# A change to a kernel

A Trainium2 kernel in raw Bass. Each change is traced through the code before it is run; then its result is given, and at the end why.

## The inputs

From the reference program:

~~~python
kernel_name = 'mk_gnn_preln_d4_gnn_r32_3c4fb7'
~~~

The reference program's inputs, by name, type and shape:

~~~text
x: float32 [3125, 64]
src: int32 [100000]
dst: int32 [100000]
edge_attr_3: float32 [100000, 3]
edge_weight: float32 [100000]
L0_gnn_W1p: float32 [128, 64]
L0_gnn_b1p: float32 [128]
L0_gnn_W1n: float32 [128, 64]
L0_gnn_b1n: float32 [128]
L0_gnn_W2p: float32 [64, 128]
L0_gnn_b2p: float32 [64]
L0_gnn_W2n: float32 [64, 128]
L0_gnn_b2n: float32 [64]
L2_gnn_W: float32 [64, 64]
L2_gnn_b: float32 [64]
L3_gnn_Wd1: float32 [3, 64]
L3_gnn_bd1: float32 [64]
L3_gnn_g1: float32 [64]
L3_gnn_b1: float32 [64]
L3_gnn_Wd2: float32 [64, 64]
L3_gnn_bd2: float32 [64]
L3_gnn_g2: float32 [64]
L3_gnn_b2: float32 [64]
L3_gnn_W1: float32 [64, 64]
L3_gnn_W2: float32 [64, 64]
L3_gnn_W3: float32 [64, 64]
~~~

## The kernel

This version passes the check below. Parts that the changes do not touch are left out, as marked.

~~~python
import concourse.bass as bass
from concourse import mybir
from contextlib import ExitStack
N_NODES, D = 3125, 64
NP, NT = 125, 25
N_EDGES = 100000
GROUP, CPG = 512, 4
BATCH = 2 * GROUP
NB = -(-N_EDGES // BATCH)
NB += NB % 2
EP = NB * BATCH
HALF = EP // 2
EC = EP // 128
TURNS = NB // 2
FREE = 2
# ... lines 16 to 21 stand in the diff
POS = {0: 0, 1: 1, 5: 2, 6: 3, 2: 0, 3: 1, 4: 2}
KIND = {0: 0, 1: 0, 5: 0, 6: 0, 2: 1, 3: 1, 4: 1}
EPS = 1e-5
def gnn_kernel(nc, x, src_seq, src_half, src_cols, dst_cols, dst_pad, dst_prev, w_seq, w_rows, attr, W1pT, b1p, W1nT, b1n,
               W2pT, b2p, W2nT, b2n, L2WT, L2b, Wd1, bd1, g1, b1, Wd2, bd2, g2, b2, W1, W2, W3, out):
    f32, i32, u8 = mybir.dt.float32, mybir.dt.int32, mybir.dt.uint8
    bf16, f8 = mybir.dt.bfloat16, mybir.dt.float8e4
    ALU, ACT, AX = mybir.AluOpType, mybir.ActivationFunctionType, mybir.AxisListType
    with ExitStack() as ctx:
        def sb(name, shape, dt=f32):
            return ctx.enter_context(nc.sbuf_tensor(name, shape, dt))
        def sem(name):
            return ctx.enter_context(nc.semaphore(name))
        def dram(name, shape, dt=f32):
            return nc.dram_tensor(name, shape, dt, kind="Internal").ap()
        T128 = dram("table128", (N_NODES, 128))
        T128A = dram("table128a", (N_NODES, 128))
        T64 = dram("table64", (N_NODES, D))
        W1T = dram("w1_table", (N_NODES, D))
# ... lines 41 to 44 left out
        STARTS = dram("w1_at_starts", (EP + N_NODES, D))
        KEEP = dram("keep_flags", (EP,), u8)
# ... lines 47 to 52 left out
        xs = sb("xs", [128, NT, D])
        h = sb("h", [128, NT, D])
        acc = sb("acc", [128, NT, D])
        sq = sb("sq", [128, NT, D])
        tab = sb("tab", [128, NT, 128])
        rows = sb("rows", [128, NT * 128])
        nid = sb("nid", [128, NT])
        nid_i = sb("nid_i", [128, NT], i32)
# ... lines 61 to 63 left out
        dinv1 = sb("dinv1", [128, NT])
# ... lines 65 to 102 left out
        keep = sb("keep", [128, 2, BATCH], u8)
        wq = sb("wq", [128, EC, 2])
        idx = sb("idx", [128, 2, 8], i32)
        Z = sb("Z", [128, NT * NCOL // 4])
        R_COLS = 2 * 8 * 128 * 2 + 2 * BATCH + 10 * GROUP
        Rg = sb("Rg", [128, R_COLS])
        region, top = [Z], [0]
# ... lines 110 to 113 left out
        def retyped(a, dt):
            return a.bitcast(dt)
        cur_i = retyped(carve(EC), i32)
        prev_i = retyped(carve(EC), i32)
        wr = carve(EC)
        keepf = carve(EC)
        keep8 = retyped(carve(EC // 4), u8)
        wpn = carve(3 * EC).rearrange("p (q e) -> p q e", q=3)
        sc = carve(3 * EC).rearrange("p (q e) -> p q e", q=3)
        qrows = carve(4 * EC).rearrange("p (e q) -> p e q", q=4)
        blast = carve(EC)
        junk = carve(EC)
        brow = carve(EC)
        brow_i = retyped(carve(EC)[0:1, :], i32)
        srcf, dstf, tpart, base_bc = (carve(EC) for _ in range(4))
        base_i, scr = retyped(carve(EC), i32), carve(EC)
        scr_base = tpart[0:1, :]
        src_ci = retyped(base_bc, i32)
        dst_ci = retyped(scr, i32)
        setup_top = top[0]
        blkrows = retyped(Z[:, 4 * EC + EC // 4:4 * EC + EC // 4 + NT * 128], i32).rearrange("p (t e) -> p t e", t=NT)
# ... lines 135 to 141 left out
        region[0], top[0] = Rg, 0
        G = carve(2 * 8 * 128).rearrange("p (h k w) -> p h k w", h=2, k=8)
        O = carve(2 * 8 * 128)
        SC = carve(2 * BATCH).rearrange("p (h e) -> p h e", h=2)
# ... lines 146 to 149 left out
        zT = G.rearrange("p h k w -> p (h k w)")[:, 0:1000].rearrange("p (h e) -> p h e", h=2)
        h1T = G.rearrange("p h k w -> p (h k w)")[:, 1000:2000].rearrange("p (h e) -> p h e", h=2)
        cnt8 = retyped(Z[:], u8).rearrange("p (t n) -> p t n", t=NT)
        cntf = retyped(Z[:], f8).rearrange("p (t n) -> p t n", t=NT)
        cols200 = sb("cols200", [128, NT * WIN], bf16)
        cols_i = sb("cols_i", [128, NT * WIN], i32)
        srow = sb("srow", [128, EC])
        qcol = sb("qcol", [128, EC])
        win_base = sb("win_base", [1, EC], i32)
        hot_p = sb("hot_p", [128, CPB[0], NP], bf16)
        hot_q = sb("hot_q", [128, CPB[0], NT * WIN], bf16)
        chk = sb("chk", [128, 10])
        chk1 = sb("chk1", [128, 1])
        span = sb("span", [1, 1])
        flag_f = sb("flag_f", [1, 1])
# ... lines 165 to 176 stand in the diff
        Dw = carve(2 * 8 * D).rearrange("p (h c u w) -> p h c u w", h=2, u=2, c=CPG)
        dT = carve(2 * GROUP).rearrange("p (h e) -> p h e", h=2)
        hold, lg, dm, lm, rr, ee, ev = (carve(GROUP) for _ in range(7))
        nbig = carve(2 * GROUP).rearrange("p (h e) -> p h e", h=2)
# ... lines 181 to 184 left out
        rows192 = Z[:, 0:NT * 192]
        arow = sb("arow", [128, 192])
        assert max(setup_top, top[0]) <= NT * NCOL // 4
        PS = ctx.enter_context(nc.psum_tensor("PS", [128, 8, 512], f32))
        def banks(a, n):
            return PS[:, a:a + n, :].rearrange("p b e -> p (b e)")
        loaded = sem("loaded")
        consts = sem("consts")
# ... lines 193 to 209 left out
        tab_ready = [sem(f"tab_ready_{k}") for k in ("main", "general")]
        tab_w = [sem(f"tab_w_{k}") for k in ("main", "general")]
        node_rows = [sem(f"node_rows_{k}") for k in ("main", "general")]
# ... lines 213 to 219 left out
        fin_w = sem("fin_w")
# ... lines 221 to 228 left out
        keep_in = [[sem(f"keep_in_{k}{i}") for i in range(2)] for k in ("main", "general")]
        idx_in = [[sem(f"idx_in_{k}{i}") for i in range(2)] for k in ("main", "general")]
# ... lines 231 to 233 left out
        counted = sem("counted")
        cnt_zero = sem("cnt_zero")
        cnt_prep = sem("cnt_prep")
        checked = sem("checked")
        chk_sum = sem("chk_sum")
# ... lines 239 to 246 stand in the diff
        chain_general = sem("chain_general")
        carry0 = [sem(f"carry0_{k}") for k in ("main", "general")]
        weighted = sem("weighted")
        transposed = [sem(f"transposed_{k}") for k in ("main", "general")]
        scanned = [sem(f"scanned_{k}") for k in ("main", "general")]
        back = [sem(f"back_{k}") for k in ("main", "general")]
        evac = [sem(f"evac_{k}") for k in ("main", "general")]
        out_done = [[sem(f"out_done_{k}{i}") for i in range(2)] for k in ("main", "general")]
# ... lines 255 to 276 left out
        def ready(b):
            return b + 1 + FREE
        def freed(b):
            return b + 1
        WIDTH = [128, 128, D, D, D, D, 128]
        TABLE = [T128, T128, T64, T64, T64, T64, T128]
# ... lines 283 to 288 left out
        def rows_of(p):
            w = 192 if p == 6 else WIDTH[p]
            return (rows192 if p == 6 else rows)[0:NP, 0:NT * w].rearrange("p (t w) -> p t w", t=NT)
        def flat(a):
            return a[0:NP].rearrange("p t d -> p (t d)")
        def bc(a, n):
            return a.unsqueeze(2).to_broadcast([a.shape[0], a.shape[1], n])
        def encoder_parts(p, n):
            if p not in (1, 5):
                return [(None, None)] * 2
            T = n + (TURNS if p == 5 else 0)
# ... lines 300 to 302 left out
        encoder_tail = [(None, (1, NB - 2)), ((1, NB - 1), None), (None, (1, NB - 1))]
# ... lines 304 to 310 left out
            return PS[0:NP, (4, 6, 5)[k // 2], (k % 2) * 256:(k % 2) * 256 + NT * WIN]
        def t_slot(p, s):
            return PS[:, 0:2, :] if p < 2 else PS[:, 2 * s:2 * s + 2, :]
        def u_slot(p, s):
# ... lines 315 to 322 stand in the diff
            def load(dst, src):
                sp.dma_start(dst, src).then_inc(loaded, 16)
            load(cur_i, dst_pad.rearrange("(p e) -> p e", p=128))
            load(prev_i, dst_prev.rearrange("(p e) -> p e", p=128))
            load(wr, w_rows)
            with nc.allow_non_contiguous_dma(reason="one dst per block of 128 edges"):
                load(brow_i, dst_pad.rearrange("(o j k) -> o j k", o=1, k=128)[:, :, 127])
# ... lines 330 to 336 stand in the diff
            load(Wcat[64:128, :], W1nT)
            load(W2cat[:, 0:64], W2pT)
            load(W2cat[:, 64:128], W2nT)
            load(bias1[:], b1p.unsqueeze(1))
            load(bias1n[:], b1n.unsqueeze(1))
            load(b2bc[:, 0, :], b2p.partition_broadcast(128))
            load(b2bc[:, 1, :], b2n.partition_broadcast(128))
            load(LWT[:], L2WT)
            load(Lb[:], L2b.partition_broadcast(128))
            load(W123[:, 0:64], W1)
            load(W123[:, 64:128], W2)
            load(W123[:, 128:192], W3)
            load(Wd1r[:], Wd1)
            for u in range(2):
                q = slice(64 * u, 64 * u + 64)
                load(Wd2b[q, q], Wd2)
                load(bdc[q, 0:1], bd1.unsqueeze(1))
                load(bdc[q, 1:2], bd2.unsqueeze(1))
                load(gcol[q, 0:1], g1.unsqueeze(1))
                load(gcol[q, 1:2], g2.unsqueeze(1))
            load(midn[:], dst_pad[HALF:HALF + 1].partition_broadcast(128))
            for u in range(2):
                q = slice(64 * u, 64 * u + 64)
# ... lines 360 to 371 left out
            zc = EC * D // 16
            for k in range(16):
                sp.dma_start(zf[:, k * zc:(k + 1) * zc], rows[:, 0:zc]).then_inc(zeroed, 16)
# ... lines 375 to 379 left out
            sp.dma_start(WC, Wd1r[:]).then_inc(dwdma, 16)
            sp.wait_ge(dwdma, 96)
            sp.dma_start(Wd1b[0:3, 0:64], WC).then_inc(dwdma, 16)
            sp.dma_start(Wd1b[3:6, 64:128], WC).then_inc(dwdma, 16)
# ... lines 384 to 393 stand in the diff
                def batch_loads(n, s, first):
                    b = n * 2 + s
                    if not first:
                        sp.wait_ge(gathered[p][s], n * 128)
                        sp.nop(nofuse=True)
                    sp.dma_start(idx[:, s, :], table[bass.ds(b, 1)].rearrange("o p k -> (o p) k")).then_inc(idx_in[kd][s], 16)
                    if p < 6:
                        sp.wait_ge(scanned[kd], freed(b0 + b))
                        sp.nop(nofuse=True)
                        sp.dma_start(keep[:, s, :], KEEP[bass.ds(b * BATCH, BATCH)].partition_broadcast(128)
                                     ).then_inc(keep_in[kd][s], 16)
                    else:
                        sp.wait_ge(transposed[kd], freed(b0 + b))
# ... lines 407 to 414 left out
                        for u in range(2):
                            sp.dma_start(keep[64 * u:64 * u + 64, s, 0:GROUP],
                                         KEEP[bass.ds(b * GROUP + u * HALF, GROUP)].partition_broadcast(64)
                                         ).then_inc(keep_in[kd][s], 16)
# ... lines 419 to 434 left out
            with sp.If(sp.value_load(flag[0:1, 0:1], min_val=0, max_val=1) != 0):
                for p in (2, 3, 4):
                    pass_loads(p)
            pass_loads(5)
            pass_loads(6)
            for s in range(2):
# ... lines 441 to 462 stand in the diff
                nc.gpsimd.indirect_dma_start(blkrows[0:NP, t, :], None, blocks,
                                             bass.IndirectOffsetOnAxis(blk_i[0:NP, t:t + 1], 0)).then_inc(blk_rows, 16)
            pool.wait_ge(last_ready, 1)
            pool.wait_ge(q_w, 16)
# ... lines 467 to 469 left out
            def pass_gathers(p):
                w, kd, pos = WIDTH[p], KIND[p], POS[p]
                ring = G6 if p == 6 else G
                pool.wait_ge(tab_w[kd], 16 * (pos + 1) + (32 if p == 6 else 0))
                if p == 6:
                    pool.wait_ge(zeroed, 16 * 16)
                    for t in range(NT):
                        nc.gpsimd.indirect_dma_start(STARTS, bass.IndirectOffsetOnAxis(start_i[0:NP, t:t + 1], 0),
                                                     acc[0:NP, t, :], None).then_inc(starts_w, 16)
                    nc.gpsimd.indirect_dma_start(midw[:, 64:128], None, W1T,
                                                 bass.IndirectOffsetOnAxis(midn[:], 0)).then_inc(mid_r, 16)
                pool.nop(nofuse=True)
                with pool.Fori(0, TURNS) as n:
                    for s in range(2):
                        pool.wait_ge(idx_in[kd][s], n * 16 + 16 * (TURNS * pos + 1))
                        pool.nop(nofuse=True)
                        pool.wait_ge(transposed[kd], n * 2 + freed(NB * pos + s))
                        pool.nop(nofuse=True)
                        for k in range(8):
                            to = (k % CPG) * 2 + k // CPG if p == 6 else k
                            table = T128A if p == 6 and k < CPG else TABLE[p]
# ... lines 491 to 493 left out
                for s in range(2):
                    pool.wait_ge(out_done[kd][s], 16 * (TURNS * (pos + 1) + 1))
# ... lines 496 to 499 left out
                dst_rows = rows_of(p)
                for t in range(NT):
                    nc.gpsimd.indirect_dma_start(dst_rows[:, t, :], None, STATES[p],
                                                 bass.IndirectOffsetOnAxis(end_i[0:NP, t:t + 1], 0)
                                                 ).then_inc(node_rows[kd], 16)
# ... lines 505 to 507 left out
            with pool.If(pool.value_load(flag[0:1, 0:1], min_val=0, max_val=1) != 0):
# ... lines 509 to 513 left out
        def _(pe):
            pe.wait_ge(tails, 1)
            nc.tensor.matmul(PS[:, 0, :], ones_row[:], brow[0:1, 0:512], start=True, stop=True)
            nc.tensor.matmul(PS[:, 1, 0:EC - 512], ones_row[:], brow[0:1, 512:EC], start=True, stop=True).then_inc(tails_t, 1)
            nc.tensor.matmul(PS[:, 6, :], ones_row[:], scr_base[:, 0:512], start=True, stop=True)
            nc.tensor.matmul(PS[:, 7, 0:EC - 512], ones_row[:], scr_base[:, 512:EC], start=True, stop=True)
            pe.wait_ge(consts, 3)
# ... lines 521 to 527 left out
            def forward(p, b, s, gather_count):
                w, kd = WIDTH[p], KIND[p]
# ... lines 530 to 532 left out
                pe.wait_ge(scanned[kd], ready(b - 1) if p < 2 else freed(b))
                pe.nop(nofuse=True)
                T = t_slot(p, s)
                for k in range(8):
                    u, c = k // CPG, k % CPG
                    last = nc.tensor.transpose(T[0:w, u, :].rearrange("p (q c) -> p q c", c=CPG)[:, :, c],
                                               G[:, s, k, 0:w], ident[:])
                last.then_inc(transposed[kd], 1)
            def backward(p, b, s):
                w, kd = WIDTH[p], KIND[p]
                pe.wait_ge(scanned[kd], ready(b))
                pe.wait_ge(evac[kd], ready(b - 1) if p < 2 else freed(b))
                pe.nop(nofuse=True)
                for k in range(8):
                    u, c = k // CPG, k % CPG
                    i = SC[0:w, s, u * GROUP:(u + 1) * GROUP].rearrange("p (q c) -> p q c", c=CPG)[:, :, c]
                    last = nc.tensor.transpose(u_slot(p, s)[:, k * w:(k + 1) * w], i, ident[0:w, 0:w])
                last.then_inc(back[kd], 1)
            def count_chunks(p, b):
                pe.wait_ge(hot, b + 1)
                pe.nop(nofuse=True)
                for k in range(CPB[p]):
                    last = nc.tensor.matmul(count_slot(k), hot_p[:, k, :], hot_q[:, k, :], start=True, stop=True)
                last.then_inc(paired, 1)
            def encode_p(layer, j):
# ... lines 558 to 565 left out
                if layer == 1 and isinstance(j, int) and j == NB - 1:
# ... lines 567 to 570 left out
            def encode_q(layer, j):
                pe.wait_ge(sq_ready[layer], j + 1)
                before = (1, j - 1) if layer == 0 else (0, j + 2)
                if layer == 1 and isinstance(j, int) and j == NB - 1:
# ... lines 575 to 578 left out
            def project(k, zw, src, rhs):
                pe.wait_ge(z_ready, k + 1)
                def turn(g):
                    t0, m = groups[g]
                    G0 = NG * k + g
                    for t in range(m):
                        last = nc.tensor.transpose(PS[0:zw, G0 % 2, t * NP:(t + 1) * NP], src[0:NP, t0 + t, 0:zw],
                                                   ident[0:NP, 0:NP])
                    last.then_inc(z_tr, 1)
                turn(0)
                for g, (t0, m) in enumerate(groups):
                    G0 = NG * k + g
                    if g + 1 < NG:
                        turn(g + 1)
                    pe.wait_ge(z_sb, G0 + 1)
                    lhs = zT[:, G0 % 2, :]
                    if k == 0:
# ... lines 596 to 600 left out
                        lhs = h1T[:, G0 % 2, :]
# ... lines 602 to 604 left out
                    for t in range(m):
                        bank, col = (4 + 2 * (G0 % 2) + t // 2, (t % 2) * ow)
                        last = nc.tensor.matmul(PS[0:NP, bank, col:col + ow], lhs[0:rhs.shape[0], t * NP:(t + 1) * NP],
                                                rhs, start=True, stop=True)
                    last.then_inc(mm_done, 1)
            def edge_pass(p):
                b0 = NB * POS[p]
                def turn(n):
                    for s, (P, Q) in enumerate(encoder_parts(p, n)):
# ... lines 614 to 625 left out
            project(0, 128, rows_of(0), W2cat[:])
            edge_pass(1)
            pe.wait_ge(chk_sum, 1)
            nc.tensor.matmul(PS[0:1, 6, 0:1], chk1[0:NP, :], ones_col[0:NP, :], start=True, stop=True).then_inc(chk_tot, 1)
            pe.wait_ge(flag_ready, 1)
# ... lines 631 to 653 stand in the diff
                    edge_pass(p)
            edge_pass(5)
            for P, Q in encoder_tail:
                if P:
# ... lines 658 to 662 left out
            b0 = NB * POS[6]
            pe.wait_ge(mid_r, 16)
            nc.tensor.matmul(PS[:, 7, 0:1], midw, ident[:, 0:1], start=True, stop=True).then_inc(mid_t, 1)
            def forward6(b, i, s, turn):
# ... lines 667 to 680 left out
                for u, part in ((0, slice(0, 64)), (1, slice(192, 256))):
                    for c in range(CPG):
                        cols = PS[64 * u:64 * u + 64, 2 + s, :].rearrange("p (q c) -> p q c", c=CPG)[:, :, c]
                        last = nc.tensor.matmul(cols, Gs[:, c, part], ident[:], start=False, stop=(c == CPG - 1),
                                                skip_group_check=True)
                last.then_inc(transposed[0], 1)
            def backward6(b, s):
                pe.wait_ge(sums_ready, b + 1 - b0)
                pe.wait_ge(evac[0], ready(b - 1))
                for q, t in enumerate((mx[:, s, 1:GROUP + 1], ss[:, s, :], nn[:, s, :])):
                    for c in range(CPG):
                        last = nc.tensor.transpose(PS[:, 4 + q, c * 128:(c + 1) * 128],
                                                   t.rearrange("p (q c) -> p q c", c=CPG)[:, :, c], ident[:])
                last.then_inc(back[0], 1)
# ... lines 695 to 700 left out
            forward6(b0 + NB - 1, NB - 1, 1, TURNS - 1)
            backward6(b0 + NB - 2, 0)
            backward6(b0 + NB - 1, 1)
        @block.scalar
        def _(act):
            def std(k, src, dst, got, done, bias):
                act.wait_ge(got, k)
                nc.scalar.activation(dst, src, ACT.Sqrt, bias=bias, scale=1.0).then_inc(done, 1)
            std(1, q4n[0:NP, :, 0:3], sdegs[0:NP], deg_ready, deg_sd, 0.0)
            std(1, var[0:NP], sd[0:NP], ln_var, ln_sd, eps[0:NP])
            def store(p, b, s, turn):
                w, kd = WIDTH[p], KIND[p]
                act.wait_ge(back[kd], ready(b))
                act.wait_ge(out_done[kd][s], turn * 16 + 16 * (TURNS * POS[p] + 1))
                o = O[:, s * 1024:s * 1024 + 8 * w]
                nc.scalar.copy(o, u_slot(p, s)[:, 0:8 * w]).then_inc(evac[kd], 1)
                act.wait_ge(evac[kd], ready(b))
                dst = seq_rows(STATES[p], w)[bass.ds(turn * 2 + s, 1)].rearrange("o p u e -> (o p) u e")
                act.dma_start(dst, o.rearrange("p (u e) -> p u e", u=2)).then_inc(out_done[kd][s], 16)
# ... lines 720 to 722 left out
            def encode_q1(layer, j):
                act.wait_ge(v_ready[layer], j + 1)
                nc.scalar.activation(lnv, PS[:, 7, :], ACT.Ln, bias=eps[:], scale=1.0).then_inc(ln_done[layer], 1)
                act.wait_ge(ln_done[layer], j + 1)
                nc.scalar.activation(rsd, lnv, ACT.Exp, scale=-0.5).then_inc(sd_ready[layer], 1)
            def encode_q2(layer, j):
# ... lines 729 to 731 left out
                nc.scalar.activation((d1, d2)[layer], yn, ACT.Gelu, bias=bcol[:, layer:layer + 1],
# ... lines 733 to 736 left out
            def take(k, zw):
                for g, (t0, m) in enumerate(groups):
                    G0 = NG * k + g
# ... lines 740 to 742 left out
                    nc.scalar.copy(zT[0:zw, G0 % 2, 0:m * NP], PS[0:zw, G0 % 2, 0:m * NP]).then_inc(z_sb, 1)
                    if k == 0:
                        act.wait_ge(h1_mm, g + 1)
                        nc.scalar.activation(h1T[:, G0 % 2, 0:m * NP], PS[:, 2 + g % 2, 0:m * NP], ACT.Relu,
                                             bias=bias1[:], scale=1.0).then_inc(h1_sb, 1)
# ... lines 748 to 753 left out
            nc.scalar.memzero(Z[:]).then_inc(cnt_zero, 1)
            def edge_pass(p):
                b0 = NB * POS[p]
                def turn(n):
                    for s, (P, Q) in enumerate(encoder_parts(p, n)):
# ... lines 759 to 766 left out
            edge_pass(0)
            take(0, 128)
            act.wait_ge(dwprep, 3)
            act.wait_ge(dwdma, 128)
# ... lines 771 to 796 stand in the diff
            std(3, var[0:NP], sd[0:NP], ln_var, ln_sd, eps[0:NP])
            edge_pass(5)
            for P, Q in encoder_tail:
                if P:
# ... lines 801 to 807 left out
            b0 = NB * POS[6]
            def reset_term(turn, s):
                act.wait_ge(keep_in[0][s], turn * 32 + (16 * TURNS * POS[6] + 32))
                nc.scalar.activation(nbig[:, s, :], keep[:, s, 0:GROUP], ACT.Identity,
                                     bias=bigcol[:], scale=BIG).then_inc(nbig_ready, 1)
# ... lines 813 to 817 left out
            def store6(b, i, s, turn):
                act.wait_ge(back[0], ready(b))
                act.wait_ge(out_done[0][s], turn * 16 + 16 * (TURNS * POS[6] + 1))
                o = O6[:, s * 1536:(s + 1) * 1536].rearrange("p (u c q w) -> p q c u w", u=2, c=CPG, q=3)
                for q in range(3):
                    last = nc.scalar.copy(o[:, q], PS[:, 4 + q, :].rearrange("p (c u w) -> p c u w", c=CPG, u=2))
                last.then_inc(evac[0], 1)
                act.wait_ge(evac[0], ready(b))
# ... lines 826 to 837 left out
            exps(NB - 1)
            store6(b0 + NB - 2, NB - 2, 0, TURNS - 1)
            store6(b0 + NB - 1, NB - 1, 1, TURNS - 1)
            act.wait_ge(z_ready, 4)
            nc.scalar.activation(flat(h), flat(h), ACT.Exp).then_inc(z_sb, 1)
            nc.scalar.activation(flat(acc), flat(acc), ACT.Exp).then_inc(z_sb, 1)
            for s in range(2):
                act.wait_ge(out_done[0][s], 16 * (TURNS * 4 + 1))
            act.wait_ge(d_w, 16 * (NB + 1))
        @block.vector
        def _(dve):
            v = nc.vector
            steps = [0]
            def link(ins):
                steps[0] += 1
                ins.then_inc(chain, 1)
                dve.wait_ge(chain, steps[0])
            TT, TS, STT = v.tensor_tensor, v.tensor_scalar, v.scalar_tensor_tensor
            v.memset(Wd2b[:], 0.0)
            v.memset(zrow[:], 0.0)
            v.memset(rows[:], 0.0).then_inc(inited, 1)
# ... lines 859 to 863 left out
            v.memset(dm15[:], 1.0 - CMAX)
# ... lines 865 to 877 left out
            link(TS(wq[:, :, 1], wq[:, :, 0], -1.0, 0.0, ALU.mult, ALU.max))
            link(TS(wq[:, :, 0], wq[:, :, 0], 0.0, None, ALU.max))
# ... lines 880 to 882 left out
            TS(wpn[:, 0, :], wr, 0.0, None, ALU.max)
            link(TS(wpn[:, 1, :], wr, -1.0, 0.0, ALU.mult, ALU.max))
            for q in range(3):
                link(v.tensor_tensor_scan(sc[:, q, :], keepf, wpn[:, q, :], 0.0, ALU.mult, ALU.add))
            link(v.tensor_reduce(kmin[:], keepf, AX.X, ALU.min))
            link(v.tensor_copy(T3[:], sc[:, :, EC - 1]))
            link(TS(K3[:], T3[:], 0.0, kmin[:], ALU.mult, ALU.add))
            link(v.memset(crow[:], 0.0))
            dve.wait_ge(consts, 2)
            v.tensor_copy(nid[:], nid_i[:]).then_inc(tails, 1)
# ... lines 893 to 900 left out
            link(v.tensor_copy(blast, banks(0, 2)[:, 0:EC]))
            for t in range(NT):
                link(TS(junk[0:NP, :], blast[0:NP, :], nid[0:NP, t:t + 1], None, ALU.is_le, ALU.add,
                        accum_out=nt_a[0:NP, t:t + 1]))
            v.tensor_copy(blk_i[0:NP], nt_a[0:NP]).then_inc(blk_ready, 1)
            dve.wait_ge(blk_rows, 16 * NT)
            blkf = tab[0:NP]
            link(TT(blkf, blkrows[0:NP], bc(nid[0:NP], 128), ALU.is_le))
            link(v.tensor_reduce(nt_b[0:NP], blkf, AX.X, ALU.add))
            link(STT(endn[0:NP], nt_a[0:NP], 128.0, nt_b[0:NP], ALU.mult, ALU.add))
            link(TS(nt_a[0:NP], endn[0:NP], -1.0, 0.0, ALU.add, ALU.max))
# ... lines 912 to 914 left out
            link(TT(q4n[0:NP, :, 0:3], q4n[0:NP, :, 0:3], bc(valid[0:NP], 3), ALU.mult))
            link(v.tensor_copy(cnt[0:NP], q4n[0:NP, :, 2]))
            link(TS(nt_b[0:NP], endn[0:NP], -1.0 - EP, None, ALU.add))
            link(TT(nt_b[0:NP], nt_b[0:NP], valid[0:NP], ALU.mult))
            link(TS(nt_b[0:NP], nt_b[0:NP], float(EP), None, ALU.add))
            link(v.tensor_copy(end_i[0:NP], nt_b[0:NP]))
            link(TS(nt_a[0:NP], nid[0:NP], float(EP), None, ALU.add))
            link(TT(nt_b[0:NP], endn[0:NP], cnt[0:NP], ALU.subtract))
            link(TT(nt_b[0:NP], nt_b[0:NP], nt_a[0:NP], ALU.subtract))
# ... lines 924 to 926 left out
            link(TS(q4n[0:NP, :, 0:2], q4n[0:NP, :, 0:2], 1.0, None, ALU.add))
            link(TS(degs[0:NP], q4n[0:NP, :, 0:2], 0.0, None, ALU.is_gt))
            link(v.tensor_scalar_max(q4n[0:NP, :, 0:2], q4n[0:NP, :, 0:2], 1e-30))
            v.tensor_scalar_max(q4n[0:NP, :, 2], q4n[0:NP, :, 2], 1.0).then_inc(deg_ready, 1)
            dve.wait_ge(deg_sd, 1)
# ... lines 932 to 937 stand in the diff
            link(TS(nt_a[0:NP], endn[0:NP], float(HALF), None, ALU.is_gt))
            link(TT(gates[0:NP], gates[0:NP], nt_a[0:NP], ALU.mult))
            TS(Wcat[64:128, :], Wcat[64:128, :], -1.0, None, ALU.mult)
            TS(nident[:], ident[:], -1.0, None, ALU.mult)
            TT(bias1[:], bias1[:], bias1n[:], ALU.subtract)
            link(TT(b2d[:], b2bc[:, 0, :], b2bc[:, 1, :], ALU.subtract))
            link(v.tensor_reduce(wm[0:3], Wd1r[:], AX.X, ALU.add))
            link(TS(wm[0:3], wm[0:3], 1.0 / D, None, ALU.mult))
            TS(Wd1r[:], Wd1r[:], wm[0:3], None, ALU.subtract).then_inc(dwprep, 1)
            dve.wait_ge(dwprep, 1)
            for u in range(2):
                q = slice(64 * u, 64 * u + 64)
                link(v.tensor_reduce(wm[q], Wd2b[q, q], AX.X, ALU.add))
                link(TS(wm[q], wm[q], 1.0 / D, None, ALU.mult))
                link(TS(Wd2b[q, q], Wd2b[q, q], wm[q], None, ALU.subtract))
            TT(Cm[:], ident[:], Vm[:], ALU.subtract).then_inc(dwprep, 1)
            dve.wait_ge(dwpe, 1)
            v.tensor_copy(bdcc[:], PS[:, 4, 0:2]).then_inc(dwprep, 1)
            def layernorm(k):
                X, Hn, Sq = xs[0:NP], h[0:NP], sq[0:NP]
                link(v.tensor_reduce(mean[0:NP], X, AX.X, ALU.add))
                link(TS(mean[0:NP], mean[0:NP], 1.0 / D, None, ALU.mult))
                link(TT(Hn, X, bc(mean[0:NP], D), ALU.subtract))
                link(TT(Sq, Hn, Hn, ALU.mult))
                link(v.tensor_reduce(var[0:NP], Sq, AX.X, ALU.add))
                TS(var[0:NP], var[0:NP], 1.0 / D, None, ALU.mult).then_inc(ln_var, 1)
                dve.wait_ge(ln_sd, k)
                link(v.reciprocal(sd[0:NP], sd[0:NP]))
                link(TT(Hn, Hn, bc(sd[0:NP], D), ALU.mult))
                link(TS(Hn, Hn, 0.0, None, ALU.max))
            def wide(a):
                return a.rearrange("p t (q d) -> p t q d", q=2)
# ... lines 970 to 983 stand in the diff
            link(TT(scr[0:1, :], brow[0:1, :], base_bc[0:1, :], ALU.subtract))
            link(v.tensor_reduce(span[:], scr[0:1, :], AX.X, ALU.max))
            TS(span[:], span[:], float(WIN - 1), None, ALU.is_gt).then_inc(cnt_prep, 1)
            v.engine_nop().then_inc(scanned[0], FREE)
            v.engine_nop().then_inc(scanned[1], FREE)
            v.engine_nop().then_inc(back[0], FREE)
            v.engine_nop().then_inc(back[1], FREE)
# ... lines 991 to 995 left out
            v.engine_nop().then_inc(counted, FREE)
            v.engine_nop().then_inc(inited, 1)
            def hot_rows(p, c):
                for k in range(CPB[p]):
                    TS(hot_p[:, k, :], cols200[:, 0:NP], srow[:, bass.ds(c + k, 1)], None, ALU.is_equal)
                    last = TS(hot_q[:, k, :], cols200[:], qcol[:, bass.ds(c + k, 1)], None, ALU.is_equal)
                last.then_inc(hot, 1)
            def add_counts(p, b, c, firsts):
                dve.wait_ge(paired, b + 1)
                for k in range(CPB[p]):
                    window = cnt8[0:NP, :, bass.ds(firsts[k], WIN)]
                    dve.wait_ge(counted, ready(c + (k - 1)))
                    TT(window, window, count_slot(k).rearrange("p (t j) -> p t j", j=WIN), ALU.add).then_inc(counted, 1)
            def edge_pass(p):
                w, kd = WIDTH[p], KIND[p]
                b0 = NB * POS[p]
                v.memset(SC[:, 1, BATCH - 1:BATCH], 0.0).then_inc(carry0[kd], 1)
                dve.wait_ge(carry0[kd], POS[p] + 1)
                def turn(n):
                    for s, (P, Q) in enumerate(encoder_parts(p, n)):
                        b = n * 2 + (b0 + s)
                        if p < 2:
                            dve.wait_ge(gathered[p][s], n * 128 + 128)
                            g = G[:, s].rearrange("p k (q d) -> p (k q) d", q=2)
                            ww = wq[:, bass.ds(n * 16 + 8 * s, 8), :].rearrange("p k q -> p (k q)")
                            TT(g, g, bc(ww, D), ALU.mult).then_inc(weighted, 1)
                            chunk = n * (2 * CPB[p]) + (s * CPB[p] + p * NB * CPB[0])
                            hot_rows(p, chunk)
                            firsts = [dve.value_load(win_base[0:1, bass.ds(chunk + k, 1)], min_val=0, max_val=N_NODES)
                                      for k in range(CPB[p])]
                        dve.wait_ge(keep_in[kd][s], n * 16 + 16 * (TURNS * POS[p] + 1))
                        dve.wait_ge(transposed[kd], ready(b))
                        dve.wait_ge(back[kd], freed(b))
                        dve.wait_ge(scanned[kd], ready(b - 1))
                        v.tensor_tensor_scan(SC[0:w, s, :], keep[0:w, s, :],
                                             t_slot(p, s).rearrange("p b e -> p (b e)")[0:w, :],
                                             SC[0:w, 1 - s, BATCH - 1:BATCH],
                                             ALU.mult, ALU.max if p == 5 else ALU.add).then_inc(scanned[kd], 1)
# ... lines 1034 to 1037 left out
            def encode(P, Q):
                if P:
# ... lines 1040 to 1043 left out
                    TS(yc[layer], PS[:, 5, :], bdcc[:, layer:layer + 1], None, ALU.add).then_inc(yc_ready[layer], 1)
# ... lines 1045 to 1053 left out
            R = rows_of(0)
            link(TT(R, R, tab[0:NP], ALU.add))
            link(TT(R[:, :, 0:64], R[:, :, 0:64], bc(dinv2[0:NP, :, 0], D), ALU.mult))
            TT(R[:, :, 64:128], R[:, :, 64:128], bc(dinv2[0:NP, :, 1], D), ALU.mult).then_inc(z_ready, 1)
            for g, (t0, m) in enumerate(groups):
                dve.wait_ge(mm_done, g + 1)
                for t in range(m):
                    o = PS[0:NP, 4 + 2 * (g % 2) + t // 2, (t % 2) * 128:(t % 2) * 128 + 128]
                    last = TT(tab[0:NP, t0 + t, :].rearrange("p (q d) -> p q d", q=2),
                              o.rearrange("p (q d) -> p q d", q=2), bc(dinv2[0:NP, t0 + t, :], D), ALU.mult)
                last.then_inc(mm_read, 1)
# ... lines 1065 to 1070 stand in the diff
            link(TT(R[:, :, 0:64], R[:, :, 0:64], bc(dinv2[0:NP, :, 0], D), ALU.mult))
            link(TT(R[:, :, 64:128], R[:, :, 64:128], bc(dinv2[0:NP, :, 1], D), ALU.mult))
# ... lines 1073 to 1079 stand in the diff
            v.tensor_copy(flag[:], flag_f[:]).then_inc(flag_ready, 1)
            layernorm(2)
            link(v.tensor_copy(acc[0:NP], h[0:NP]))
            link(TT(tab[0:NP, :, 0:64], h[0:NP], bc(dinv1[0:NP], D), ALU.mult))
            dve.wait_ge(flag_ready, 1)
            general = dve.value_load(flag[0:1, 0:1], min_val=0, max_val=1)
            with dve.If(general == 0):
                fast = [0]
                def step(ins):
# ... lines 1089 to 1112 stand in the diff
                    slow[0] += 1
                    ins.then_inc(chain_general, 1)
                    dve.wait_ge(chain_general, slow[0])
                v.engine_nop().then_inc(tab_ready[1], 1)
                for p in (2, 3, 4):
                    edge_pass(p)
                    node_rows_in(p)
                    R = rows_of(p)
                    step(TT(R, R, bc(dinv1[0:NP], D), ALU.mult))
                    step(TT(acc[0:NP], acc[0:NP], R, ALU.add))
                    if p < 4:
                        TT(tab[0:NP, :, 0:64], R, bc(dinv1[0:NP], D), ALU.mult).then_inc(tab_ready[1], 1)
            link(STT(xs[0:NP], acc[0:NP], 0.25, xs[0:NP], ALU.mult, ALU.add))
            layernorm(3)
            v.tensor_copy(tab[0:NP, :, 0:64], h[0:NP]).then_inc(tab_ready[0], 1)
# ... lines 1128 to 1131 left out
            TT(h[0:NP], h[0:NP], rows_of(5), ALU.add).then_inc(z_ready, 1)
            for g, (t0, m) in enumerate(groups):
                G0 = NG + g
                dve.wait_ge(mm_done, G0 + 1)
                for t in range(m):
                    o = PS[0:NP, 4 + 2 * (G0 % 2) + t // 2, (t % 2) * 64:(t % 2) * 64 + 64]
                    last = TT(xs[0:NP, t0 + t, :], xs[0:NP, t0 + t, :], o, ALU.add)
                last.then_inc(mm_read, 1)
            dve.wait_ge(mm_read, 2 * NG)
            link(TT(xs[0:NP], xs[0:NP], Lb[0:NP].unsqueeze(1).to_broadcast([NP, NT, D]), ALU.add))
            layernorm(4)
            v.engine_nop().then_inc(z_ready, 1)
            for g, (t0, m) in enumerate(groups):
                G0 = 2 * NG + g
                dve.wait_ge(mm_done, G0 + 1)
                for t in range(m):
                    o = PS[0:NP, 4 + 2 * (G0 % 2) + t // 2, (t % 2) * 192:(t % 2) * 192 + 192]
                    v.tensor_copy(acc[0:NP, t0 + t, :], o[:, 0:64])
                    v.tensor_copy(rows_of(0)[:, t0 + t, 0:64], o[:, 128:192])
                    v.tensor_copy(rows_of(0)[:, t0 + t, 64:128], o[:, 64:128])
                    last = v.tensor_copy(tab[0:NP, t0 + t, :], o[:, 64:192])
                last.then_inc(mm_read, 1)
            dve.wait_ge(mm_read, 3 * NG)
# ... lines 1155 to 1163 left out
            b0 = NB * POS[6]
            with dve.Fori(0, TURNS) as n:
                for s in range(2):
# ... lines 1167 to 1169 left out
                    dve.wait_ge(transposed[0], ready(i + b0))
# ... lines 1171 to 1174 left out
                    dve.wait_ge(back[0], freed(i + b0))
# ... lines 1176 to 1181 left out
                    dve.wait_ge(m_ready, ready(i))
                    TT(dm, mx[:, s, 0:GROUP], mx[:, s, 1:GROUP + 1], ALU.subtract).then_inc(dm0_ready, 1)
                    dve.wait_ge(dm0_ready, i + 1)
                    TT(dm, dm, nbig[:, s, :], ALU.add).then_inc(dm_ready, 1)
                    TT(lm, lg, mx[:, s, 1:GROUP + 1], ALU.subtract).then_inc(lm_ready, 1)
# ... lines 1187 to 1194 left out
            R = rows_of(6)
            mB, sB, nB = R[:, :, 0:64], R[:, :, 64:128], R[:, :, 128:192]
            A = arow[0:NP].unsqueeze(1).to_broadcast([NP, NT, 192])
            H, C, Q = h[0:NP], acc[0:NP], sq[0:NP]
            link(TS(nt_a[0:NP], gates[0:NP], -1.0, BIG, ALU.add, ALU.mult))
            link(TT(C, A[:, :, 0:64], bc(gates[0:NP], D), ALU.mult))
            link(TT(C, C, bc(nt_a[0:NP], D), ALU.add))
            link(TT(Q, mB, C, ALU.max))
            link(TT(H, mB, Q, ALU.subtract))
            TT(C, C, Q, ALU.subtract).then_inc(z_ready, 2)
            dve.wait_ge(z_sb, 3 * NG + 2)
            link(TT(sB, sB, H, ALU.mult))
            link(TT(nB, nB, H, ALU.mult))
# ... lines 1208 to 1213 left out
            TT(xs[0:NP], xs[0:NP], nB, ALU.add).then_inc(fin_ready, 1)
# ... lines 1215 to 1221 left out
def kernel(**inputs):
# ... lines 1223 to 1225 left out
    def padded(a, fill):
        return np.concatenate([a, np.full((EP - N_EDGES,) + a.shape[1:], fill, a.dtype)])
    src = padded(np.asarray(inputs['src']), 0)
    dst = padded(np.asarray(inputs['dst']), N_NODES)
    w = padded(np.asarray(inputs['edge_weight']), 0)
    att = padded(np.asarray(inputs['edge_attr_3']), 0)
    def in_batches(a):
        return a.reshape(NB, 2, 128, CPG).transpose(0, 2, 1, 3).reshape(NB, 128, 8)
# ... lines 1234 to 1258 left out
~~~

## The check

Each version is built for the chip and then run in the instruction-level simulator with its race detector on. The run must end, and the outputs must be finite and agree with the reference within bounds. A version can fail by a data race, a semaphore race, a deadlock, NaN or inf, wrong values, a read of memory that it has not written, or a refusal by the build. The simulator fills memory that was never written with NaN and refuses most reads of bytes that still belong to an earlier tile.

## Change 1, to the kernel above

~~~diff
--- before.py
+++ after.py
@@ -16,6 +16,7 @@
 BIG = 1.0e30
 ROUND = 12582912.0
 WIN, CMAX = 8, 16
+ACT_CHECKS = 7
 COUNT_SCALE = 512.0
 NCOL = 3136
 CPB = (4, 4)
@@ -165,12 +166,10 @@
         flag = sb("flag", [1, 1], i32)
         ones_col = sb("ones_col", [128, 1])
         dm15 = sb("dm15", [128, 1])
-        I2 = sb("I2", [128, D])
-        chk_junk = retyped(G.rearrange("p h k w -> p (h k w)"), u8)[:, 0:NT * NCOL // 10]
-        hm = retyped(sq[:].rearrange("p t d -> p (t d)"), bf16).rearrange("p (t w) -> p t w", t=NT)
-        lw = retyped(h[:].rearrange("p t d -> p (t d)")[:, 0:NT * D // 2], bf16).rearrange("p (t w) -> p t w", t=NT)
-        YH = rows[:, 0:N_NODES]
-        YL = Rg[0:64, 0:N_NODES]
+        dinv1s = sb("dinv1s", [128, NT])
+        chk_junk = retyped(O[:], u8)[:, 0:NT * NCOL // 10]
+        chk_junk2 = retyped(SC.rearrange("p h e -> p (h e)"), u8)[:, 0:NT * NCOL // 10]
+        parts = [retyped(a[:, 0:NT * 96], bf16).rearrange("p (t w) -> p t w", t=NT) for a in (rows, Rg)]
         region[0], top[0] = Z, 0
         G6 = carve(2 * 8 * 128).rearrange("p (h k w) -> p h k w", h=2, k=8)
         O6 = carve(2 * 8 * 192)
@@ -239,8 +238,6 @@
         chk_tot = sem("chk_tot")
         flag_ready = sem("flag_ready")
         split = sem("split")
-        y_mm = sem("y_mm")
-        y_sb = sem("y_sb")
         r_mm = sem("r_mm")
         r_read = sem("r_read")
         chain_fast = sem("chain_fast")
@@ -315,8 +312,11 @@
             return banks(2, 2) if p < 2 else PS[:, 4 + 2 * s, :]
         groups = [(4 * g, min(4, NT - 4 * g)) for g in range(-(-NT // 4))]
         NG = len(groups)
-        node_cols = [(c, min(512, N_NODES - c)) for c in range(0, N_NODES, 512)]
-        node_groups8 = [(t, min(8, NT - t)) for t in range(0, NT, 8)]
+        def counts_piece(k):
+            n = NT * NCOL // 10
+            return retyped(Z[0:NP], u8)[:, k * n:(k + 1) * n]
+        def round_slot(r, g):
+            return banks(2 * ((NG * r + g) % 4), 2).rearrange("p (t w) -> p t w", t=4)
         block = ctx.enter_context(nc.Block())
         @block.sync
         def _(sp):
@@ -330,7 +330,7 @@
                 load(win_base[:], dst_pad.rearrange("(o j k) -> o j k", o=1, k=128)[:, :, 0])
             load(src_ci, src_cols)
             load(dst_ci, dst_cols)
-            load(xs[0:NP], x.rearrange("(p t) d -> p t d", p=NP))
+            load(xs[0:NP], x.rearrange("(t p) d -> p t d", p=NP))
             load(junk, w_seq)
             sp.wait_ge(inited, 1)
             load(Wcat[0:64, :], W1pT)
@@ -384,10 +384,10 @@
             def pass_loads(p):
                 w, kd = WIDTH[p], KIND[p]
                 sp.wait_ge(tab_ready[kd], POS[p] + 1)
-                sp.dma_start(TABLE[p].rearrange("(p t) w -> p t w", p=NP), tab[0:NP, :, 0:w]).then_inc(tab_w[kd], 16)
+                sp.dma_start(TABLE[p].rearrange("(t p) w -> p t w", p=NP), tab[0:NP, :, 0:w]).then_inc(tab_w[kd], 16)
                 if p == 6:
-                    sp.dma_start(T128A.rearrange("(p t) w -> p t w", p=NP), rows_of(0)).then_inc(tab_w[kd], 16)
-                    sp.dma_start(W1T.rearrange("(p t) w -> p t w", p=NP), acc[0:NP]).then_inc(tab_w[kd], 16)
+                    sp.dma_start(T128A.rearrange("(t p) w -> p t w", p=NP), rows_of(0)).then_inc(tab_w[kd], 16)
+                    sp.dma_start(W1T.rearrange("(t p) w -> p t w", p=NP), acc[0:NP]).then_inc(tab_w[kd], 16)
                     sp.wait_ge(starts_w, 16 * NT)
                 table = src_half if p == 6 else src_seq
                 b0 = NB * POS[p]
@@ -441,22 +441,16 @@
                 sp.wait_ge(out_done[0][s], 16 * (4 * TURNS + 1))
             sp.dma_start(arow[0:NP, :], S192[HALF - 1].partition_broadcast(NP)).then_inc(arow_r, 16)
             sp.wait_ge(fin_ready, 1)
-            sp.dma_start(out.rearrange("(p t) d -> p t d", p=NP), xs[0:NP]).then_inc(fin_w, 16)
+            sp.dma_start(out.rearrange("(t p) d -> p t d", p=NP), xs[0:NP]).then_inc(fin_w, 16)
             sp.wait_ge(fin_w, 16)
         @block.gpsimd
         def _(pool):
             nc.gpsimd.memset(ident[:], 0.0).then_inc(consts, 1)
-            nc.gpsimd.iota(nid_i[:], pattern=[[1, NT]], base=0, channel_multiplier=NT).then_inc(consts, 1)
+            nc.gpsimd.iota(nid_i[:], pattern=[[NP, NT]], base=0, channel_multiplier=1).then_inc(consts, 1)
             pool.wait_ge(consts, 2)
             nc.gpsimd.affine_select(out=ident[:], in_=ident[:], compare_op=ALU.not_equal, fill=1.0, base=0,
                                     pattern=[[-1, 128]], channel_multiplier=1).then_inc(consts, 1)
             nc.gpsimd.iota(cols_i[:], pattern=[[1, NT * WIN]], base=0, channel_multiplier=0).then_inc(consts, 1)
-            nc.gpsimd.memset(I2[:], 0.0).then_inc(consts, 1)
-            pool.wait_ge(consts, 5)
-            for u in range(2):
-                nc.gpsimd.affine_select(out=I2[:], in_=I2[:], compare_op=ALU.not_equal, fill=COUNT_SCALE, base=-64 * u,
-                                        pattern=[[-1, D]], channel_multiplier=1).then_inc(consts, 1)
-                pool.wait_ge(consts, 6 + u)
             pool.wait_ge(blk_ready, 1)
             blocks = dst_pad.rearrange("(j k) -> j k", k=128)
             for t in range(NT):
@@ -631,23 +625,16 @@
             general = pe.value_load(flag[0:1, 0:1], min_val=0, max_val=1)
             with pe.If(general == 0):
                 for r in range(3):
-                    pe.wait_ge(split, r + 1)
-                    for k, (c0, w) in enumerate(node_cols):
-                        if 7 * r + k >= 2:
-                            pe.wait_ge(y_sb, 2 * (7 * r + k) - 2)
-                        for part, (lhs, m) in enumerate(((hm, 128), (lw, 64))):
-                            for t in range(NT):
-                                last = nc.tensor.matmul(PS[0:m, 2 * (k % 2) + part, 0:w], lhs[0:NP, t, :],
-                                                        cntf[0:NP, t, c0:c0 + w], start=(t == 0), stop=(t == NT - 1))
-                            last.then_inc(y_mm, 1)
-                    pe.wait_ge(y_sb, 14 * (r + 1))
-                    for g, (t0, m) in enumerate(node_groups8):
-                        if 4 * r + g >= 2:
-                            pe.wait_ge(r_read, 4 * r + g - 1)
+                    for g, (t0, m) in enumerate(groups):
+                        if NG * r + g >= 4:
+                            pe.wait_ge(r_read, NG * r + g - 3)
                         for t in range(m):
-                            o = PS[0:NP, 4 + 2 * (g % 2), t * D:(t + 1) * D]
-                            nc.tensor.matmul(o, YH[:, t0 + t::NT], I2[:], start=True, stop=False)
-                            last = nc.tensor.matmul(o, YL[:, t0 + t::NT], I2[0:64, :], start=False, stop=True)
+                            targets = slice((t0 + t) * NP, (t0 + t) * NP + 128)
+                            for q in range(NT):
+                                if g == 0 and t == 0 and q % 4 == 0:
+                                    pe.wait_ge(split, NG * r + q // 4 + 1)
+                                last = nc.tensor.matmul(round_slot(r, g)[:, t, 0:192], cntf[0:NP, q, targets],
+                                                        parts[r % 2][0:NP, q, :], start=(q == 0), stop=(q == NT - 1))
                         last.then_inc(r_mm, 1)
             with pe.If(general != 0):
                 for p in (2, 3, 4):
@@ -771,26 +758,14 @@
             act.wait_ge(d_w, 16)
             edge_pass(1)
             act.wait_ge(counted, ready(EC - 1))
-            flat8 = retyped(Z[:], u8)
-            piece = NT * NCOL // 10
-            for k in range(10):
+            for k in range(ACT_CHECKS):
                 if k:
                     act.wait_ge(checked, k)
-                nc.scalar.activation(chk_junk[0:NP], flat8[0:NP, k * piece:(k + 1) * piece], ACT.Relu, bias=dm15[0:NP],
+                nc.scalar.activation(chk_junk[0:NP], counts_piece(k), ACT.Relu, bias=dm15[0:NP],
                                      scale=1.0, accum_out=chk[0:NP, k:k + 1]).then_inc(checked, 1)
             std(2, var[0:NP], sd[0:NP], ln_var, ln_sd, eps[0:NP])
             act.wait_ge(flag_ready, 1)
             general = act.value_load(flag[0:1, 0:1], min_val=0, max_val=1)
-            with act.If(general == 0):
-                for r in range(3):
-                    for k, (c0, w) in enumerate(node_cols):
-                        e = 2 * (7 * r + k)
-                        if k == 0 and r:
-                            act.wait_ge(r_mm, 4 * r)
-                        act.wait_ge(y_mm, e + 1)
-                        nc.scalar.copy(YH[:, c0:c0 + w], PS[:, 2 * (k % 2), 0:w]).then_inc(y_sb, 1)
-                        act.wait_ge(y_mm, e + 2)
-                        nc.scalar.copy(YL[:, c0:c0 + w], PS[0:64, 2 * (k % 2) + 1, 0:w]).then_inc(y_sb, 1)
             with act.If(general != 0):
                 for p in (2, 3, 4):
                     edge_pass(p)
@@ -932,6 +907,7 @@
             link(v.reciprocal(sdegs[0:NP], sdegs[0:NP]))
             link(TT(dinv2[0:NP], sdegs[0:NP, :, 0:2], degs[0:NP], ALU.mult))
             link(TT(dinv1[0:NP], sdegs[0:NP, :, 2], valid[0:NP], ALU.mult))
+            link(TS(dinv1s[0:NP], dinv1[0:NP], COUNT_SCALE, None, ALU.mult))
             dve.wait_ge(dwdma, 80)
             link(v.tensor_copy(midn_f[:], midl[:]))
             link(TS(gates[0:NP], nid[0:NP], midn_f[0:NP], None, ALU.is_equal))
@@ -970,14 +946,14 @@
             layernorm(1)
             link(TT(tab[0:NP, :, 0:64], h[0:NP], bc(dinv2[0:NP, :, 0], D), ALU.mult))
             TT(tab[0:NP, :, 64:128], h[0:NP], bc(dinv2[0:NP, :, 1], D), ALU.mult).then_inc(tab_ready[0], 1)
-            dve.wait_ge(consts, 5)
+            dve.wait_ge(consts, 4)
             link(v.tensor_copy(cols200[:], cols_i[:]))
             link(v.tensor_copy(srcf, src_ci))
             link(v.tensor_copy(dstf, dst_ci))
-            link(TS(scr, srcf, -float(NT // 2), 1.0 / NT, ALU.add, ALU.mult))
-            link(TS(scr, scr, ROUND, None, ALU.add))
-            link(TS(srow[:], scr, -ROUND, None, ALU.add))
-            link(STT(tpart, srow[:], -float(NT), srcf, ALU.mult, ALU.add))
+            link(TS(tpart, srcf, -float(NP // 2), 1.0 / NP, ALU.add, ALU.mult))
+            link(TS(tpart, tpart, ROUND, None, ALU.add))
+            link(TS(tpart, tpart, -ROUND, None, ALU.add))
+            link(STT(srow[:], tpart, -float(NP), srcf, ALU.mult, ALU.add))
             link(v.tensor_copy(base_bc, banks(6, 2)[:, 0:EC]))
             link(TT(dstf, dstf, base_bc, ALU.subtract))
             link(STT(qcol[:], tpart, float(WIN), dstf, ALU.mult, ALU.add))
@@ -1065,6 +1041,11 @@
             dve.wait_ge(mm_read, NG)
             v.engine_nop().then_inc(tab_ready[0], 1)
             edge_pass(1)
+            dve.wait_ge(counted, ready(EC - 1))
+            dve.wait_ge(back[0], ready(2 * NB - 1))
+            for k in range(ACT_CHECKS, 10):
+                link(TS(chk_junk2[0:NP], counts_piece(k), CMAX - 0.5, None, ALU.is_gt, ALU.add,
+                        accum_out=chk[0:NP, k:k + 1]))
             node_rows_in(1)
             R = rows_of(1)
             link(TT(R, R, tab[0:NP], ALU.add))
@@ -1073,7 +1054,7 @@
             link(TT(sq[0:NP], R[:, :, 0:64], R[:, :, 64:128], ALU.subtract))
             link(TT(sq[0:NP], sq[0:NP], b2d[0:NP].unsqueeze(1).to_broadcast([NP, NT, D]), ALU.add))
             link(STT(xs[0:NP], sq[0:NP], 0.0, xs[0:NP], ALU.max, ALU.add))
-            dve.wait_ge(checked, 10)
+            dve.wait_ge(checked, ACT_CHECKS)
             v.tensor_reduce(chk1[0:NP], chk[0:NP], AX.X, ALU.add).then_inc(chk_sum, 1)
             dve.wait_ge(chk_tot, 1)
             link(TS(flag_f[:], PS[0:1, 6, 0:1], 0.0, span[:], ALU.is_gt, ALU.max))
@@ -1089,24 +1070,29 @@
                     fast[0] += 1
                     ins.then_inc(chain_fast, 1)
                     dve.wait_ge(chain_fast, fast[0])
+                def split_rows(r, t0, m):
+                    X = tab[0:NP, t0:t0 + m, 0:64]
+                    high, mid, low = (parts[r % 2][0:NP, t0:t0 + m, 64 * i:64 * i + 64] for i in range(3))
+                    step(v.tensor_copy(high, X))
+                    step(TT(X, X, high, ALU.subtract))
+                    step(v.tensor_copy(mid, X))
+                    step(TT(X, X, mid, ALU.subtract))
+                    v.tensor_copy(low, X).then_inc(split, 1)
+                for t0, m in groups:
+                    split_rows(0, t0, m)
+                dve.wait_ge(split, NG)
                 for r in range(3):
-                    X = tab[0:NP, :, 0:64]
-                    H, M, L = hm[0:NP, :, 0:64], hm[0:NP, :, 64:128], lw[0:NP]
-                    step(v.tensor_copy(H, X))
-                    step(TT(X, X, H, ALU.subtract))
-                    step(v.tensor_copy(M, X))
-                    step(TT(X, X, M, ALU.subtract))
-                    v.tensor_copy(L, X).then_inc(split, 1)
-                    dve.wait_ge(split, r + 1)
-                    for g, (t0, m) in enumerate(node_groups8):
+                    for g, (t0, m) in enumerate(groups):
                         Y = tab[0:NP, t0:t0 + m, 0:64]
-                        dve.wait_ge(r_mm, 4 * r + g + 1)
-                        TT(Y, PS[0:NP, 4 + 2 * (g % 2), 0:m * D].rearrange("p (t d) -> p t d", d=D),
-                           bc(dinv1[0:NP, t0:t0 + m], D), ALU.mult).then_inc(r_read, 1)
-                        dve.wait_ge(r_read, 4 * r + g + 1)
+                        dve.wait_ge(r_mm, NG * r + g + 1)
+                        v.tensor_reduce(Y, round_slot(r, g)[0:NP, 0:m, 0:192].rearrange("p t (q d) -> p t d q", q=3),
+                                        AX.X, ALU.add).then_inc(r_read, 1)
+                        dve.wait_ge(r_read, NG * r + g + 1)
+                        step(TT(Y, Y, bc(dinv1s[0:NP, t0:t0 + m], D), ALU.mult))
                         step(TT(acc[0:NP, t0:t0 + m], acc[0:NP, t0:t0 + m], Y, ALU.add))
                         if r < 2:
                             step(TT(Y, Y, bc(dinv1[0:NP, t0:t0 + m], D), ALU.mult))
+                            split_rows(r + 1, t0, m)
             with dve.If(general != 0):
                 slow = [0]
                 def step(ins):
~~~

### Trace

1. Hunks in order.
 - `ACT_CHECKS = 7` is added.
 - `I2`, `hm`, `lw`, `YH`, `YL` go. `dinv1s`, `chk_junk` on `O`, `chk_junk2` on `SC`, and `parts` on `rows` and `Rg` come.
 - `y_mm`, `y_sb` go.
 - `counts_piece` and `round_slot` (PSUM banks 0-7) come; `node_cols`, `node_groups8` go.
 - The node layout becomes `(t p)` in the loads, tables, `out` and the `nid_i` iota; the `I2` ops on Pool go.
 - PE: one matmul stage per round replaces two.
 - ACT: 7 checks rather than 10; the `YH`/`YL` copies go.
 - DVE: `dinv1s`; `consts` 5 becomes 4; `srow`/`tpart` are swapped; three checks are added; the split and round loop is rewritten.

2. Layout. Node n = t*125 + p. The iota with `[[NP, NT]]`, multiplier 1, gives exactly this, and `x`, the tables, `W1T` and `out` all use `(t p)`. `tpart` becomes round((src-62)/125), so src 124 gives round(0.496) = 0 and src 125 gives round(0.504) = 1. `srow` becomes src - 125*t, in 0..124, matched against `cols200[:, 0:NP]`; `qcol` is 8t + dst - base. The counts therefore sit at [p, t, target]. Consistent.

3. Does the early write of `tpart` destroy `scr_base` (its row 0) before PE reads it? PE's matmuls from `scr_base` precede its later setup work, and `dve.wait_ge(dwpe, 1)` stands before this block. The old `STT(tpart, ...)` also preceded the copy of banks 6-7. The line that increments `dwpe` is left out. `scr` (`dst_ci`) is copied to `dstf` before reuse. Nothing visible opens here.

4. `consts`: memset 1, iota 2, affine_select 3, `cols_i` 4. The DVE wait at 4 is met and covers `cols_i`; PE waits for 3. Closed.

5. Matmul shapes. `targets` at t = 24 is 3000..3128, within NCOL 3136. The output is 128 partitions by 192 columns. `round_slot` views 1024 columns as 4 x 256, so tiles start at columns 0 and 256 of a bank and end at 448: no bank is crossed. The extra three targets land on partitions 125-127, and the reduce reads `[0:NP]`. `parts` takes 2400 fp32 words = 4800 bf16 = 25*192. In `Rg` that covers `G` (2048 words) and 352 words of `O`.

6. Round semaphores. Groups: NG = 7. In round 0, group 0, t 0, q = 0, 4, ..., 24 waits for `split` 1..7, which matches seven `split_rows(0)`. Round 1 waits for 8..14, round 2 for 15..21; 21 increments in all. Slot reuse at index i = 4 waits `r_read` 1, the read of index 0; at i = 20 it waits 17, the read of index 16. DVE waits `r_mm` i+1. No cycle: round r+1's splits come after each group's reduce, and PE finishes all 7 groups of round r with only earlier reads.

7. Does `split_rows(2)` overwrite `parts[0]` under PE? It starts after `r_mm` 8, in round 1, which reads `parts[1]`. Round 0 has ended by then. `split_rows(1)` writes `parts[1]` while round 0 reads `parts[0]`. Closed by the alternation.

8. Values. A count byte n read as fp8 is n/512 for n up to 16; COUNT_SCALE = 512 moves into `dinv1s`, written with `link` before use. The ACT check gives relu(n-15), positive from 16; the DVE check is n > 15.5, also from 16. The accumulating `TS` form already appears with `junk`. All ten `chk` columns are filled: 0-6 by ACT, 7-9 by DVE. The DVE waits `checked` 7 before the sum.

9. `chk_junk2` on `SC`: 7840 of 8192 bytes. PE reads `SC` in `backward`; `dve.wait_ge(back[0], ready(2 * NB - 1))` makes the last backward transpose of pass 1 complete first. The scans are covered by the same wait, since `backward` waits `scanned` for each of them, and the carry memset of the next pass is after the links. Closed.

10. `chk_junk` on `O`: 7840 of 8192 bytes. Who else touches `O`? `store` does: `nc.scalar.copy(o, ...)` into `O[:, s*1024 : s*1024 + 8*w]`, then `act.dma_start(dst, o...).then_inc(out_done[kd][s], 16)`. With w = 128 in pass 1, slot 0 is bytes 0-4095 and slot 1 is 4096-8191. Both are read by DMAs after `store` returns.

11. What orders those reads before the junk write? Inside the loop, `store` waits `out_done[kd][s]` at turn*16 + 16*(49*POS+1). At pass 1, turn 48, that is 16*98, the completion of turn 47's DMA. The DMAs of turn 48 itself bring `out_done` to 16*99, and no printed ACT line waits for that before the checks. After `edge_pass(1)` stands `act.wait_ge(counted, ready(EC - 1))`, then for k = 0 the activation into `chk_junk[0:NP]` with no further wait.

12. Can `counted` imply the DMA is done? EC = 784; it counts DVE's `add_counts`, which waits on `paired` from PE. Neither depends on `out_done`. Pool waits `out_done` at 16*(49*2+1) = 16*99 before the node-row gathers, but ACT does not wait on Pool here, and DVE's `node_rows_in(1)` comes later. Issuing the DMA from ACT's queue gives no order: the Trainium skill's DMA page says the SDMA engines finish independently and only the full semaphore count shows completion. The old scratch was `G`, read by PE transposes rather than by an output DMA, so the old code needed no such wait.

13. ACT lines 759-766 of `edge_pass` are left out; a wait there at the end is not visible, and the passing code had no need for one. The activation writes bytes 0-7839 for partitions 0-124, overlapping both slots still being stored.

14. Remaining: `parts[1]` over `Rg` in the fast branch comes after `flag_ready`, thus after `checked` and node rows, so the `O` reads are done by then. Banks 5 and 7 are new for the rounds; PE starts only after `flag_ready`, which follows ACT's and DVE's pass-1 work.

15. Forecast: the rounds, layout and check arithmetic hold together. The fault met is ACT's first check writing `O` while the last two output DMAs of pass 1 read it, with nothing printed ordering them. That is an SBUF data race; wrong stored states would be a secondary consequence.

Verdict before the run: it fails with a data race (chance of passing: 20 in 100).

### Result

The version failed with a data race.

~~~text
RaceCondition: Single-core race (core 0)
WRITE(Rg) without proper synchronization with prior op READ(Rg) that updates out_done_main0 to 1584, but this WRITE only waited on out_done_main0 >= 1568. The prior op is SDMA packets on HWDGE queue of Activation (qActDynamicHW) engines 0,1,2,3,4,5,6,7,8,9,10,11,12,13,14,15 (#243 on engine 0).
Prior Instruction I-4991 : ACT DMACopy out=[dt.float32@states128_set:R[Activation_tmp_4989][[512, 128], [65536, 2], [1, 512]], R64[Activation_bcreg1_lo:Activation_bcreg1_hi]] in=[dt.float32@Rg_set+2048:[[11264, 128], [512, 2], [1, 512]], R64[Activation_bcreg1_lo:Activation_bcreg1_hi]] queue=qActDynamicHW mode=Copy oob_is_err=True cce_op=AluOpType.bypass single_packet=False ant_dge_precooked=True  update:S[out_done_main0]+=16
Current Instruction I-5016 : ACT Activation wait:S[counted]>=786 out=[dt.uint8@Rg_set+8192:[[45056, 125], [1, 7840]], dt.float32@chk_set:[[10, 125], [1, 1]]] in=[dt.uint8@Z_set:[[78400, 125], [1, 7840]], dt.float32@dm15_set:[[1, 125], [1, 1]], 1, 0] func=ActivationFunctionType.Relu  update:S[checked]++1
~~~

## Trying a fix

Step 11 names it: WRITE(Rg) is the first `chk_junk` activation, READ(Rg) the turn-48 store of `O`, 1568 the in-loop wait, 1584 the missing one. Same slip: PE leaves its rounds without the last `r_read`, though DVE still reads banks 5 and 7, which the encoder reuses.

~~~diff
--- before.py
+++ after.py
@@ -637,4 +637,5 @@
                                                         parts[r % 2][0:NP, q, :], start=(q == 0), stop=(q == NT - 1))
                         last.then_inc(r_mm, 1)
+                pe.wait_ge(r_read, 3 * NG)
             with pe.If(general != 0):
                 for p in (2, 3, 4):
@@ -759,4 +760,6 @@
             edge_pass(1)
             act.wait_ge(counted, ready(EC - 1))
+            for s in range(2):
+                act.wait_ge(out_done[0][s], 16 * (TURNS * 2 + 1))
             for k in range(ACT_CHECKS):
                 if k:
~~~

Both slots' waits at 16 * 99 = 1584 cover every pass-1 store before scratch overwrites `O`; the DMAs need nothing later from ACT, so no cycle arises. PE's wait for 21 is met by DVE's 21 reduces and guards banks the encoder likely writes early in pass 5. Remaining risk: another fault in the rewritten rounds, never reached by the first run, or in the DVE checks. That risk is moderate, so a pass is likelier than not. Chance of passing: 77 in 100.

The patched version passed the check.

The pass confirms that waiting for 1584 on both slots closes the race; no chip ran it. It gives up the overlap of ACT's first check with pass 1's last stores, and keeps `O` as scratch. The `r_read` wait for 21 adds order that no message asked for. "DVE still reads banks 5 and 7" should be "may still read": that hazard was guessed at left-out encoder lines, and the wait, never run alone, is unproven.

## Why change 1 failed

A wait inside a ring protects a buffer against the transfer one turn back, so a writer that follows the loop still needs order after the last transfer of each slot that it overwrites. The completion semaphore is the only thing that supplies it here. Before the change the scratch lay on `G`: no output DMA reads it, and its last readers, the forward transposes, finish before the last scans and stores of pass 1.

A chip would be exposed as well, and the stored rows could carry scratch bytes.

The trace in hindsight. The forecast was right, and steps 10 to 12 decided it. One sentence of step 12, "Neither depends on `out_done`", is too broad: DVE waits on `back`, PE's `backward` on `evac`, and ACT raises `evac` only after its `out_done` wait in `store`. So `counted` follows earlier counts, though not the last one, and the conclusion holds. Step 13 left open a wait in the left-out part of `edge_pass`; the message settles that doubt. Step 3 leaned on the unseen increment of `dwpe`, and the patched version's pass found no race there. Step 14 looked at how the rounds enter banks 5 and 7, not at how they leave them; the patched version orders that exit, and its run cannot say whether it had to. The remark of step 15 on wrong stored states was not tested.

To carry over. When scratch moves onto a buffer that a DMA stores from, compare the last wait on that DMA's semaphore that is ordered before the scratch write, on whichever engine it stands, with the count of the last store: a ring's waits inside the loop leave the last transfer of each slot uncovered.
